# A change to a kernel

A Trainium2 kernel in raw Bass. Each change is traced through the code before it is run; then its result is given, and at the end why.

## The inputs

From the reference program:

~~~python
kernel_name = 'mk_perceiver_d1_seqx_r8_2fc7fd'
~~~

The reference program's inputs, by name, type and shape:

~~~text
x: float32 [64, 32, 256]
ctx_1024: float32 [64, 257, 128]
L0_xattn_Wq: float32 [256, 2048]
L0_xattn_Wk: float32 [128, 2048]
L0_xattn_Wv: float32 [128, 2048]
L0_xattn_Wo: float32 [2048, 256]
L0_xattn_gq: float32 [128]
L0_xattn_gk: float32 [128]
L0_attn_w_qkv: float32 [384, 256]
L0_attn_w_proj: float32 [256, 256]
L0_attn_q_gain: float32 [16]
L0_ffn_Wg: float32 [256, 8]
L0_ffn_W1: float32 [8, 256, 352]
L0_ffn_W3: float32 [8, 256, 352]
L0_ffn_W2: float32 [8, 352, 256]
L0_ffn_sw1: float32 [256, 352]
L0_ffn_sw3: float32 [256, 352]
L0_ffn_sw2: float32 [352, 256]
~~~

## The kernel

This version passes the check below. Parts that the changes do not touch are left out, as marked.

~~~python
from contextlib import ExitStack
import numpy as np
import concourse.bass as bass
from concourse import mybir
F32 = mybir.dt.float32
F16 = mybir.dt.float16
BF16 = mybir.dt.bfloat16
U32 = mybir.dt.uint32
I32 = mybir.dt.int32
ALU = mybir.AluOpType
ACT = mybir.ActivationFunctionType
AX = mybir.AxisListType
P = 128
BATCH, SQ, DIM = 64, 32, 256
SKV, CDIM = 257, 128
H, D = 16, 128
NB = P // SQ
TILES = BATCH // NB
G = H // 4
# ... lines 20 to 22 left out
AH, AKV, AD = 16, 4, 16
QKV = (AH + 2 * AKV) * AD
E, FF = 8, 352
CAP = BATCH * SQ // E
FC = 3
# ... lines 28 to 41 left out
        self.tile = {"fin": TILES - 2, "last": TILES - 1}.get(kind, i)
# ... lines 43 to 46 left out
FIN = Period("fin")
LAST = Period("last")
AHEAD = {"A0", "A1", "A2", "A3", "AN", "gAN", "an", "a0", "a1"}
class Events:
    def __init__(self, sem, unit=1, **names):
        self.sem, self.unit, self.names = sem, unit, names
        names.setdefault("fin", [n for n in names.get("full", ()) if n not in AHEAD])
    def before(self, p):
        start = 0
        for kind, times in KINDS:
            n = len(self.names.get(kind, ()))
            if kind == p.kind:
                return (p.i * n + start) * self.unit
            start += n * times
        raise ValueError(p.kind)
    def at(self, p, name):
        return self.before(p) + (list(self.names[p.kind]).index(name) + 1) * self.unit
    def after(self, p, name):
        return self.at(p, name) + self.unit
    def turn(self, p, name):
        return self.at(p, name) - self.unit
# ... lines 68 to 70 left out
class Chain:
    def __init__(self, eng, sem, counts, name):
        self.eng, self.sem, self.counts, self.name = eng, sem, counts, name
# ... lines 74 to 82 left out
    def leave(self):
        if self.p is not None:
# ... lines 85 to 90 left out
            self.eng.wait_ge(self.sem, self.base + self.n)
            self.seen = self.n
ORDER = {
    "PE": """pt3 K4 o3 K5 f X rk0 K6 Q xt1 K7 qkv QP rx s0 qk sc rk1 s1 rk2 A0 pt0 pv rk3 s2 st pr s3 A1 pt1 o0 xt2 lg
              A2 pos o1 pt2 A3 o2""".split(),
    "ACT": """tl3 ph3 K4 oh3 K5 X K6 Q rk0 xt1 gRQ K7 qkv gqkv gKN1 QP qk e0 rk1 sc rk2 A0 tl0 ph0 pv rk3 e1 e2 A1 tl1
              ph1 xt2 oh0 e3 lg A2 oh1 tl2 ph2 A3 oh2 gAN""".split(),
    "DVE": """dp3 K4 do3 K5 X XL f K6 Q RQ K7 qkv KN1 rq qr rx s0 kn1 sc i0 s1 sm A0 dp0 ys yv s2 i1 s3 pr i2 ln2 A1
              dp1 do0 lg i3 pos A2 do1 dp2 A3 AN an do2""".split(),
# ... lines 100 to 113 stand in the diff
    "DVE": """wk low KL KNL K0 K1 X K2 XL wql K3 gg KN0 kn0 Q W0l wt0 W1l K4 RQ rq wt1 rx M01 wt K5 M23 tw s0 s1 i0 K6 dp0 i1 K7 KN1 kn1 do0 dp1 s2 A0 A1 s3 i2 A2 dp2 do1 i3 do2 A3 AN an""".split(),
    "POOL": """hl h1 h3 h2 h0 rkl X r0 r1 fill cl c0 n0 c1 n1 a0 a1 r2 c2 r3 n2 c3""".split(),
}
def steps_of(engine, p):
# ... lines 118 to 124 stand in the diff
         "pr": "E", "X": "E", "xt2": "D", "Q": BANKS, "lg": "D", "rx": "D", "QP": BANKS, "pos": "D", "W0": BANKS, "W1": BANKS,
         "M01": BANKS, "M23": BANKS, "tw": BANKS, "KL": BANKS, "rkl": "4"}
for _b in range(NB):
    SLOTS |= {f"rk{_b}": "45", f"s{_b}": BANKS, f"pt{_b}": "45D", f"o{_b}": "E"}
for _t in range(TILES):
    SLOTS |= {f"U{_t}": BANK_PAIRS[_t], f"D{_t}": "E"}
for _j in range(8):
    SLOTS |= {f"K{_j}": BANKS, f"A{_j % 4}": BANKS}
def slot_events(sem, slot):
    names = {p.kind: [s for s in steps_of("PE", p) if slot in SLOTS[s]] for p in (PRO, FULL, FIN, LAST)}
    names["expert"] = {"0": ["h"], "1": [], "2": ["h"], "3": [], "4": [], "5": [], "D": ["dn"], "E": ["xt"]}[slot]
    return Events(sem, **names)
def steps_among(engine, p, names):
    return [s for s in steps_of(engine, p) if s in names]
def entries(engine, p, name):
    return steps_among(engine, p, [f"{name}{b}" for b in range(NB)])
def build(nc, t):
    with ExitStack() as ctx:
        def sb(name, shape, dt=F32):
            return ctx.enter_context(nc.sbuf_tensor(name, shape, dt))
        def sem(name):
            return ctx.enter_context(nc.semaphore(name))
        consts = sb("consts_sb", [P, N_CONST])
        at = dict(zip(CONSTS, np.cumsum([0] + [CONSTS[n] for n in CONSTS]).tolist()))
# ... lines 149 to 162 left out
        sw13 = sb("sw13", [P, KC, 2, FC * P])
        sw2 = sb("sw2", [P, FC, DIM])
# ... lines 165 to 177 left out
        rq = sb("rq", [P, NB * G])
# ... lines 179 to 201 left out
        prob = sb("prob", [P, NB, G, SKV])
# ... lines 203 to 214 left out
        qkv = sb("qkv", [P, QKV])
# ... lines 216 to 224 left out
        sc = sb("sc", [P, AH, SQ])
# ... lines 226 to 244 left out
        pos = sb("pos", [P, 1])
# ... lines 246 to 268 left out
        AB = ctx.enter_context(nc.psum_tensor("AB", [P, 4, 512], F32))
        C = ctx.enter_context(nc.psum_tensor("C", [P, 2, 512], F32))
        Db = ctx.enter_context(nc.psum_tensor("Db", [P, 512], F32))
        Eb = ctx.enter_context(nc.psum_tensor("Eb", [P, 512], F32))
# ... lines 273 to 290 left out
        filled = {s: slot_events(sem(f"filled_{s}"), s) for s in BANKS + "45DE"}
        drained = {s: slot_events(sem(f"drained_{s}"), s) for s in BANKS + "45DE"}
# ... lines 293 to 300 left out
        oh_ready = Events(sem("oh_ready"), pro=entries("ACT", PRO, "oh"), full=entries("ACT", FULL, "oh"), last=["oh3"])
# ... lines 302 to 314 left out
        split_ready = Events(sem("split_ready"), pro=steps_among("POOL", PRO, ["hl", "h0", "h1", "h2", "h3", "a0", "a1"]),
                             full=steps_among("POOL", FULL, ["a0", "a1", "h2", "h3"]))
        rk_ready = Events(sem("rk_ready"), pro=steps_among("DVE", PRO, ["KNL", "kn0", "kn1", "an"]),
                          full=steps_among("DVE", FULL, ["kn1", "an"]))
        rqt_ready = Events(sem("rqt_ready"), **fills)
        rq_ready = Events(sem("rq_ready"), **fills)
        chains = ["KN0", "KN1", "RQ", "qkv", "AN"]
        squares_ready = Events(sem("squares_ready"), pro=steps_among("DVE", PRO, chains), full=steps_among("DVE", FULL, chains),
                               last=["qkv"])
        guesses = ["gKN0", "gKN1", "gRQ", "gqkv", "gAN"]
        log_ready = Events(sem("log_ready"), pro=steps_among("ACT", PRO, guesses), full=steps_among("ACT", FULL, guesses),
                           last=["gqkv"])
        guess_ready = Events(sem("guess_ready"), pro=steps_among("ACT", PRO, guesses), full=steps_among("ACT", FULL, guesses),
                             last=["gqkv"])
        high_steps = ["wq0", "wq1", "W0a", "W0b", "W1a", "W1b", "M0a", "M0b", "M1a", "M1b", "X"]
        hi_ready = Events(sem("hi_ready"), pro=steps_among("ACT", PRO, high_steps), full=["X"])
        rkx_ready = Events(sem("rkx_ready"), pro=["last"] + entries("POOL", PRO, "r"), full=entries("POOL", FULL, "r"))
        bias_ready = Events(sem("bias_ready"), pro=entries("DVE", PRO, "s"), full=entries("DVE", FULL, "s"))
        exp_done = Events(sem("exp_done"), pro=entries("ACT", PRO, "e"), full=entries("ACT", FULL, "e"))
        sinv_ready = Events(sem("sinv_ready"), pro=entries("DVE", PRO, "i"), full=entries("DVE", FULL, "i"))
        last_steps = ["c0", "c1", "c2", "c3", "cl"]
        cn_ready = Events(sem("cn_ready"), pro=steps_among("POOL", PRO, last_steps), full=steps_among("POOL", FULL, last_steps))
        ph_ready = [Events(sem(f"ph_ready{k}"), pro=entries("ACT", PRO, "ph"), full=entries("ACT", FULL, "ph"), last=["ph3"])
                    for k in range(KT)]
        p_ready = Events(sem("p_ready"), pro=entries("POOL", PRO, "n"), full=entries("POOL", FULL, "n"), last=["n3"])
        var_ready = Events(sem("var_ready"), pro=["X"], full=["X", "ln1", "ln2"], last=["ln1", "ln2"])
        rstd_ready = Events(sem("rstd_ready"), pro=["X"], full=["X", "ln1", "y", "ln2"], last=["ln1", "y", "ln2"])
        xn_ready = Events(sem("xn_ready"), pro=["X"], full=["X", "ln1", "ln2"], last=["ln1", "ln2"])
        heads_ready = Events(sem("heads_ready"), full=["h"], last=["h"])
        sc_ready = Events(sem("sc_ready"), full=["h"], last=["h"])
        ex_ready = Events(sem("ex_ready"), full=["h"], last=["h"])
        exT_ready = Events(sem("exT_ready"), full=["h"], last=["h"])
        ysq_ready = Events(sem("ysq_ready"), full=["h"], last=["h"])
        yred_ready = Events(sem("yred_ready"), full=["h"], last=["h"])
# ... lines 349 to 356 stand in the diff
        TAG_PARTS = ((0, 2), (2, E))
        start_dve = Events(sem("start_dve"),
                           pro=["ones"] + steps_among("DVE", PRO, ["low", "wt", "gg", "wql", "W0l", "W1l"]))
        rows_in = [sem(f"rows_in{e}") for e in range(E)]
        up_in = [sem(f"up_in{e}") for e in range(E)]
        down_in = [sem(f"down_in{e}") for e in range(E)]
        gathered = [sem(f"gathered{e}") for e in range(E)]
        added = Events(sem("added"), expert=["a0", "a1"])
        put = [sem(f"put{k}") for k in range(4)]
# ... lines 366 to 375 left out
        LATE_LOADS = ((wg[:], d["wg"]), (sw13[:], d["sw13"]), (sw2[:], d["sw2"]))
# ... lines 377 to 380 left out
        ew13 = [x[:, 0:KC * 2 * FC * P].rearrange("p (k w f) -> p k w f", k=KC, w=2) for x in spare]
        turned = [x[:, KC * 2 * FC * P:KC * 2 * FC * P + DIM].rearrange("p (k n) -> p k n", k=KC) for x in spare]
        back = [x[:, KC * 2 * FC * P + DIM:KC * 2 * FC * P + 2 * DIM] for x in spare]
        rkx_words = rkx[:].rearrange("p a k n -> p (a k n)")
        ew2 = [w[:].bitcast(F32)[:, 0:FC * DIM] for w in (wk_hi, wk_lo)] + [rkx_words[:, FC * DIM * k:FC * DIM * (k + 1)] for k in range(2)]
        ew2 = [w.rearrange("p (f n) -> p f n", f=FC) for w in ew2]
# ... lines 387 to 390 left out
        esig = [prob_words[:, FC * CAP * k:FC * CAP * (k + 1)].rearrange("p (f n) -> p f n", f=FC) for k in range(2)]
        usig, uhT = ([own, prob_words[:, at_:at_ + FC * P].rearrange("p (f n) -> p f n", f=FC)]
                     for own, at_ in ((sig, 2 * NB * G * SKV // 4), (hT, 2 * NB * G * SKV // 4 + FC * P)))
        xdT = prob_words[:, 2 * FC * CAP:2 * FC * CAP + KC * CAP].rearrange("p (k n) -> p k n", k=KC)
        ehT = [pT_words[k][:, 0:FC * CAP].rearrange("p (f n) -> p f n", f=FC) for k in range(2)]
        eo = [flat_view(oT[:, 4 * k:4 * k + 4], "p a n", 2) for k in range(4)]
        rest = [x[:, 2 * n:2 * n + 2, :].rearrange("p a n -> p (a n)") for x in (pxT, px) for n in range(8)]
        bank = {s: AB[:, n] for n, s in enumerate(BANKS)} | {"4": C[:, 0], "5": C[:, 1]}
        def turned_of(n):
            return turned[n % 4] if n < TILES - 1 else xn2T
# ... lines 401 to 408 left out
        def all_of(ap):
            return ap.rearrange("p a n -> p (a n)")
# ... lines 411 to 413 left out
        def _(sp):
# ... lines 415 to 428 left out
            def store_halfway(p):
                sp.wait_ge(drained["E"].sem, drained["E"].at(p, "pr"))
                sp.dma_start(d["out"][bass.ds(p.tile * P, P), :], x2[:]).then_inc(x2_out.sem, 16)
                sp.wait_ge(drained["D"].sem, drained["D"].at(p, "xt2"))
                sp.dma_start(turned_rows[bass.ds(p.tile * P, P), :], xn2T[:].rearrange("p k n -> p (k n)")).then_inc(xn2T_out.sem, 16)
            def early_loads(p):
                i = p.early + 1
                sp.wait_ge(xn_ready.sem, xn_ready.at(p, "X"))
# ... lines 437 to 453 left out
                sp.wait_ge(drained["D"].sem, drained["D"].at(p, "f"))
# ... lines 455 to 479 left out
            with sp.Fori(0, TILES - 2) as i:
# ... lines 481 to 483 left out
            p = FIN
# ... lines 485 to 489 left out
            def load_rows():
                sp.wait_ge(scattered.sem, scattered.at(LAST, "scat"))
# ... lines 492 to 499 left out
            sp.wait_ge(filled["3"].sem, filled["3"].at(p, "QP"))
# ... lines 501 to 505 left out
            for e in range(4):
                load_up(e)
            sp.wait_ge(filled["3"].sem, filled["3"].at(p, "K7"))
            for e in range(2):
                load_down(e)
            sp.wait_ge(filled["5"].sem, filled["5"].at(p, "rk3"))
            for e in range(2, 4):
                load_down(e)
            store_halfway(p)
            sp.wait_ge(xn2T_out.sem, xn2T_out.at(p, "o"))
# ... lines 516 to 525 stand in the diff
                    load_back(n + 4)
                if n == 9:
                    load_rows()
            for e in range(4, E):
                q = Period("expert", e - 4)
                sp.wait_ge(filled["2"].sem, filled["2"].at(q, "h"))
                load_up(e)
                sp.wait_ge(filled["D"].sem, filled["D"].at(q, "dn"))
                load_down(e)
            for k in range(4):
                sp.wait_ge(put[k], 2 * 2 * 16)
        @block.tensor
        def _(pe):
# ... lines 539 to 541 left out
            def mm(out, lhsT, rhs, start=True, stop=True):
                return pe.matmul(out, lhsT, rhs, start=start, stop=stop)
            def two_chunks(out, lhsT, rhs):
                mm(out, lhsT[0], rhs[0], stop=False)
                return mm(out, lhsT[1], rhs[1], start=False)
# ... lines 547 to 550 left out
            def keys(p, step, hi, lo, m):
                for n, s in enumerate(BANKS):
# ... lines 553 to 557 left out
                    mm(AB[0:m, n], hi, wk_hi[:, cols], stop=False)
                    mm(AB[0:m, n], hi, wk_lo[:, cols], start=False, stop=False)
                    mm(AB[0:m, n], lo, wk_hi[:, cols], start=False).then_inc(filled[s].sem, 1)
# ... lines 561 to 565 left out
            def step_X(p):
                pe.wait_ge(xn_ready.sem, xn_ready.at(p, "X"))
                if p.kind == "pro":
                    pe.wait_ge(consts_in.sem, consts_in.at(p, "all"))
                start(p, "X")
                turn_chunks(Eb, xn).then_inc(filled["E"].sem, 1)
# ... lines 572 to 577 left out
            def step_Q(p):
                if p.kind == "pro":
                    pe.wait_ge(start_dve.sem, start_dve.at(p, "wql"))
                pe.wait_ge(hi_ready.sem, hi_ready.at(p, "X"))
                for n, s in enumerate(BANKS):
                    pe.wait_ge(drained[s].sem, drained[s].turn(p, "Q"))
# ... lines 584 to 587 left out
                    if n == 0:
                        pe.wait_ge(drained["E"].sem, drained["E"].at(p, "X"))
# ... lines 590 to 592 left out
            def step_QP(p):
                if p.kind == "pro":
                    pe.wait_ge(start_dve.sem, start_dve.at(p, "W1l"))
                for n, s in enumerate(BANKS):
                    pe.wait_ge(drained[s].sem, drained[s].turn(p, "QP"))
# ... lines 598 to 634 left out
            def step_rkl(p):
                pe.wait_ge(rkx_ready.sem, rkx_ready.at(p, "last"))
# ... lines 637 to 655 left out
            def turn_probs(p, b):
# ... lines 657 to 662 left out
                pe.wait_ge(drained["D"].sem, drained["D"].turn(p, f"pt{b}"))
                mm(Db[0:LK, 0:P], plast[:, b], ident16[:]).then_inc(filled["D"].sem, 1)
            def attend(p, b):
# ... lines 666 to 678 left out
                pe.wait_ge(drained["D"].sem, drained["D"].at(p, f"pt{b}"))
                mm(Eb[:], cl_rows[:, b], pTl[:, b % 2], start=False).then_inc(filled["E"].sem, 1)
            def step_f(p):
                pe.wait_ge(oh_ready.sem, oh_ready.at(p, "oh3"))
# ... lines 683 to 686 left out
                pe.wait_ge(drained["E"].sem, drained["E"].at(p, "o3"))
                for h in range(H):
                    ins = mm(Db[:, 0:DIM], o_halves[:, 1, h], wvo_hi[:, h], start=False, stop=h == H - 1)
                ins.then_inc(filled["D"].sem, 1)
            def step_xt1(p):
                pe.wait_ge(xn_ready.sem, xn_ready.at(p, "ln1"))
                start(p, "xt1")
                turn_chunks(Eb, xn1).then_inc(filled["E"].sem, 1)
            def step_rx(p):
                pe.wait_ge(rqt_ready.sem, rqt_ready.at(p, 0))
                start(p, "rx")
                mm(Db[:, 0:NB * H], spread32[:], rqm[:].rearrange("p n m -> p (n m)")).then_inc(filled["D"].sem, 1)
            def step_qkv(p):
                pe.wait_ge(drained["E"].sem, drained["E"].at(p, "xt1"))
                start(p, "qkv")
                two_chunks(Db[:, 0:QKV], [xn1T[:, k] for k in range(KC)],
                           [wqkv[:, k] for k in range(KC)]).then_inc(filled["D"].sem, 1)
            def step_qk(p):
                pe.wait_ge(heads_ready.sem, heads_ready.at(p, "h"))
                for n, s in enumerate("45"):
                    pe.wait_ge(drained[s].sem, drained[s].turn(p, "qk"))
# ... lines 708 to 710 left out
            def step_sc(p):
                for s in "45":
                    pe.wait_ge(drained[s].sem, drained[s].at(p, "qk"))
                for s in BANKS:
                    pe.wait_ge(drained[s].sem, drained[s].turn(p, "sc"))
# ... lines 716 to 724 left out
            def step_pv(p):
# ... lines 726 to 729 left out
                for kv in range(AKV):
                    for b, s in enumerate(BANKS):
                        rows = slice(SQ * b, SQ * (b + 1))
                        ins = mm(AB[SQ * kv:SQ * (kv + 1), b, 0:P], vals[rows, kv], probs[rows, :, kv])
                        if kv == AKV - 1:
                            ins.then_inc(filled[s].sem, 1)
            def step_pr(p):
                for s in BANKS:
                    pe.wait_ge(drained[s].sem, drained[s].at(p, "pv"))
                start(p, "pr")
                for i in range(4):
                    ins = mm(Eb[:, 0:DIM], yT[:, i], wproj[:, i], start=i == 0, stop=i == 3)
                ins.then_inc(filled["E"].sem, 1)
            def step_st(p):
                pe.wait_ge(yred_ready.sem, yred_ready.at(p, "h"))
                start(p, "st")
                mm(Db[:, 0:1], yred, ones[:, 0:1]).then_inc(filled["D"].sem, 1)
            def step_xt2(p):
                pe.wait_ge(xn_ready.sem, xn_ready.at(p, "ln2"))
                start(p, "xt2")
                turn_chunks(Db, xn2).then_inc(filled["D"].sem, 1)
            def step_lg(p):
                pe.wait_ge(drained["D"].sem, drained["D"].at(p, "xt2"))
                start(p, "lg")
                two_chunks(Db[:, 0:E], [xn2T[:, k] for k in range(KC)], [wg[:, k] for k in range(KC)])\
                    .then_inc(filled["D"].sem, 1)
            def up(out, w13, which, xT):
                for f in range(FC):
# ... lines 758 to 760 left out
            def shared_up(p, n):
                if n < TILES - 1:
                    pe.wait_ge(turned_in[n % 4], 16 * (n // 4 + 1))
                else:
                    pe.wait_ge(drained["D"].sem, drained["D"].at(p, "xt2"))
                for w, s in enumerate(BANK_PAIRS[n]):
                    pe.wait_ge(drained[s].sem, drained[s].turn(p, f"U{n}"))
                    up(lambda f: bank[s][:, P * f:P * (f + 1)], sw13, w, turned_of(n)).then_inc(filled[s].sem, 1)
            def step_pos(p):
                pe.wait_ge(onehot_ready.sem, onehot_ready.at(p, "h"))
                start(p, "pos")
                mm(Db[:, 0:E], tri, onehot[:], stop=False)
# ... lines 773 to 782 stand in the diff
            for n in range(TILES):
                steps |= {f"U{n}": (lambda p, n=n: shared_up(p, n)), f"D{n}": (lambda p, n=n: shared_down(p, n))}
            steps["rx"] = step_rx
            steps |= {f"K{j}": (lambda p, j=j: step_K(p, j)) for j in range(8)}
            steps |= {f"A{j}": (lambda p, j=j: step_K(p, j, ahead=True)) for j in range(4)}
            for b in range(NB):
                steps |= {f"rk{b}": (lambda p, b=b: rk_rows(p, b)), f"s{b}": (lambda p, b=b: scores(p, b)),
                          f"pt{b}": (lambda p, b=b: turn_probs(p, b)), f"o{b}": (lambda p, b=b: attend(p, b))}
            steps |= {"M01": lambda p: step_M(p, "M01", 0), "M23": lambda p: step_M(p, "M23", 8), "tw": step_tw,
                      "W0": lambda p: step_W(p, 0), "W1": lambda p: step_W(p, 1), "KL": step_KL, "rkl": step_rkl}
            for step in steps_of("PE", PRO):
                steps[step](PRO)
            pe.wait_ge(weights2_in.sem, weights2_in.at(PRO, "all"))
            with loop(pe) as i:
                p = Period("full", i)
                for step in steps_of("PE", p):
                    steps[step](p)
            for step in steps_of("PE", FIN):
                steps[step](FIN)
            for step in steps_of("PE", LAST):
                steps[step](LAST)
            def expert_turn(p, e):
                pe.wait_ge(rows_in[e], 16)
                pe.wait_ge(drained["E"].sem, drained["E"].turn(p, "xt"))
                for c in range(KC):
                    for a in range(2):
                        ins = pe.transpose(Eb[:, CAP * c + P * a:CAP * c + P * (a + 1)],
                                           xrows[e][:, a, P * c:P * (c + 1)], ident)
                ins.then_inc(filled["E"].sem, 1)
            def expert_up(p, e):
                pe.wait_ge(up_in[e], 16)
                pe.wait_ge(drained["E"].sem, drained["E"].at(p, "xt"))
# ... lines 815 to 818 left out
            def expert_down(p, e):
                pe.wait_ge(down_in[e], 16)
                pe.wait_ge(drained["2"].sem, drained["2"].at(p, "h"))
                pe.wait_ge(drained["D"].sem, drained["D"].turn(p, "dn"))
                for a in range(2):
                    for f in range(FC):
                        ins = mm(Db[:, DIM * a:DIM * (a + 1)], ehT[e % 2][:, f, P * a:P * (a + 1)], ew2[e % 4][:, f],
                                 start=f == 0, stop=f == FC - 1)
                ins.then_inc(filled["D"].sem, 1)
# ... lines 828 to 837 left out
        def _(act):
# ... lines 839 to 849 left out
            def step_QP(p):
                for n, s in enumerate(BANKS):
                    act.wait_ge(filled[s].sem, filled[s].at(p, "QP"))
# ... lines 853 to 855 left out
            def step_X(p):
                act.wait_ge(filled["E"].sem, filled["E"].at(p, "X"))
                nc.scalar.copy(x_hi[:].rearrange("p k n -> p (k n)"), Eb[:, 0:DIM]).then_inc(hi_ready.sem, 1)
# ... lines 859 to 870 left out
                act.wait_ge(filled["E"].sem, filled["E"].at(p, f"o{b}"))
# ... lines 872 to 880 left out
                act.wait_ge(filled["D"].sem, filled["D"].at(p, f"pt{b}"))
# ... lines 882 to 884 left out
                ins.then_inc(drained["D"].sem, 1)
# ... lines 886 to 905 left out
            def exps(p, b):
                act.wait_ge(bias_ready.sem, bias_ready.at(p, f"s{b}"))
                for g in range(G):
                    ins = nc.scalar.activation(prob[:, b, g], prob[:, b, g], ACT.Exp,
                                               bias=nbias[:, b, g:g + 1], scale=rq[:, G * b + g:G * b + g + 1],
                                               accum_out=ssum[:, b, g:g + 1])
                ins.then_inc(exp_done.sem, 1)
            def step_sc(p):
                act.wait_ge(sc_ready.sem, sc_ready.at(p, "h"))
                nc.scalar.activation(all_of(ex), all_of(sc[:]), ACT.Exp).then_inc(ex_ready.sem, 1)
            def sigmoid(p, n, out, x):
                nc.scalar.activation(out, x, ACT.Exp, scale=-1.0).then_inc(sig_exp.sem, 1)
                act.wait_ge(sig_exp.sem, sig_exp.at(p, f"e{n}"))
                nc.scalar.activation(out, out, ACT.Ln, bias=1.0).then_inc(sig_exp.sem, 1)
                act.wait_ge(sig_exp.sem, sig_exp.at(p, f"l{n}"))
                return nc.scalar.activation(out, out, ACT.Exp, scale=-1.0)
            def flat2(x):
                return x[:, :, :].rearrange("p k n -> p (k n)")
# ... lines 924 to 933 stand in the diff
            def step_pv(p):
                for b, s in enumerate(BANKS):
                    act.wait_ge(filled[s].sem, filled[s].at(p, "pv"))
                    ins = nc.scalar.copy(yT.rearrange("p i (b q) -> p b i q", b=NB)[:, b],
                                         AB[:, b, 0:P].rearrange("p (i q) -> p i q", q=SQ))
                    ins.then_inc(drained[s].sem, 1)
                for s in BANKS:
                    act.wait_ge(drained[s].sem, drained[s].at(p, "pv"))
                nc.scalar.activation(all_of(ysq), all_of(yT), ACT.Square).then_inc(ysq_ready.sem, 1)
# ... lines 943 to 948 left out
            def step_xt2(p):
                act.wait_ge(xn2T_out.sem, xn2T_out.before(p))
                drain(p, "xt2", "D", flat2(xn2T), Db[:, 0:DIM])
            def step_qk(p):
                for n, s in enumerate("45"):
                    drain(p, "qk", s, all_of(headsT[:, AKV * n:AKV * (n + 1)]), C[:, n])
            steps = {
                "X": step_X, "QP": step_QP, "Q": lambda p: square_keys(p, "Q", P, qn2),
# ... lines 957 to 959 left out
                "xt1": lambda p: drain(p, "xt1", "E", flat2(xn1T), Eb[:, 0:DIM]),
                "qkv": lambda p: drain(p, "qkv", "D", qkv[:], Db[:, 0:QKV]),
                "qk": step_qk,
                "sc": step_sc,
                "pv": step_pv,
                "xt2": step_xt2,
                "lg": step_lg,
            }
            for n in range(TILES):
                steps[f"U{n}"] = lambda p, n=n: shared_sigmoid(p, n)
            steps |= {f"{k}{j}": (lambda p, k=k, j=j: square_keys(p, f"{k}{j}", P, kn2[:, H * j:H * (j + 1)]))
                      for k, n in (("K", 8), ("A", 4)) for j in range(n)}
            steps |= {"KL": lambda p: square_keys(p, "KL", BATCH, knl), "tw": step_tw,
                      "rkl": lambda p: drain(p, "rkl", "4", flat2(rk_last), C[:, 0, 0:G * BATCH])}
# ... lines 974 to 1001 left out
            def expert_turn(p):
                drain(p, "xt", "E", flat2(xdT), Eb[:])
            def expert_exp(p, e):
                act.wait_ge(filled["0"].sem, filled["0"].at(p, "h"))
                sigmoid(p, "", flat2(esig[e % 2]), PAIR[0].rearrange("p a n -> p (a n)")[:, 0:FC * CAP]).then_inc(sig_ready.sem, 1)
            act.wait_ge(tagged.sem, tagged.at(LAST, "own"))
            for k, (e0, e1) in enumerate(TAG_PARTS):
                act.dma_start(tags[:, e0:e1], tag_rows[CAP * e0:CAP * e1].rearrange("(e p a) c -> p e (a c)", p=P, a=2))                    .then_inc(tags_in[k], 16)
# ... lines 1010 to 1015 left out
        def _(pool):
# ... lines 1017 to 1024 left out
            def split(p, b, ahead=False):
                cols = slice(SKV * b, SKV * (b + 1))
                pool.wait_ge(ctxT_in[b].sem, ctxT_in[b].after(p, 0) if ahead else ctxT_in[b].at(p, 0))
                gate()
                halves(c_hi[:, cols], c_lo[:, cols], ctxT[:, cols])
            def rsqrt(p, name, n):
                if name == "y":
                    pool.wait_ge(drained["D"].sem, drained["D"].at(p, "st"))
# ... lines 1033 to 1036 left out
            def spread(p, b):
                if b >= 2:
                    pool.wait_ge(rk_ready.sem, rk_ready.at(p, "kn1"))
# ... lines 1040 to 1054 left out
            def normalise(p, b):
# ... lines 1056 to 1063 left out
                last = prob[:, b, :, SKV - 1]
# ... lines 1065 to 1067 left out
                pool.tensor_tensor(part[2], last, part[0], ALU.subtract).then_inc(p_ready.sem, 1)
            def split_rows(p, b):
                pool.wait_ge(ctxn_in[b].sem, ctxn_in[b].at(p, 0))
                if p.kind != "pro":
                    pool.wait_ge(filled["E"].sem, filled["E"].at(p, "o3") if b == 3 else filled["E"].before(p))
# ... lines 1073 to 1076 left out
            def split_last(p):
# ... lines 1078 to 1080 left out
                else:
                    pool.wait_ge(filled["E"].sem, filled["E"].at(p, "o3"))
# ... lines 1083 to 1145 left out
            def put_sums(e):
                for a in range(2):
                    pool.wait_ge(added.sem, added.at(Period("expert", e), f"a{a}"))
                    pool.indirect_dma_start(d["out"], token_of(e, a), eo[e % 4][:, a], None, bounds_check=TOKENS - 1,
                                            oob_is_err=False).then_inc(put[e % 4], 16)
            for k in range(4):
                pool.wait_ge(sum_out[k], 16 * len(range(k, TILES - 1, 4)))
# ... lines 1153 to 1164 left out
        def _(dve):
# ... lines 1166 to 1212 left out
            def sums_from_stats(m, stats, tiles, sums):
                st = stats.rearrange("p j n (two s) -> p j (n two) s", two=2)
# ... lines 1215 to 1218 left out
            def key_norms(p, m, n, stats, src, out, event):
                for s in BANKS:
                    dve.wait_ge(drained[s].sem, drained[s].at(p, {"KNL": "KL", "KN0": "K3", "AN": "A3", "KN1": "K7"}[event]))
# ... lines 1222 to 1231 left out
            def step_kn(p, part):
                refined(p, f"KN{part}", all_of(rk[:, NB * part:NB * (part + 1)])).then_inc(rk_ready.sem, 1)
            def step_an(p):
                dve.wait_ge(rkx_ready.sem, rkx_ready.at(p, "r1"))
                refined(p, "AN", all_of(rk[:, 0:NB])).then_inc(rk_ready.sem, 1)
# ... lines 1237 to 1239 left out
            def step_XL(p):
                dve.wait_ge(hi_ready.sem, hi_ready.at(p, "X"))
                V.tensor_tensor(all_of(x_lo[:]), Eb[:, 0:DIM], all_of(x_hi[:]), ALU.subtract)\
                    .then_inc(drained["E"].sem, 1)
            def step_RQ(p):
                for s in BANKS:
                    dve.wait_ge(drained[s].sem, drained[s].at(p, "Q"))
                sums_from_stats(P, qst[:], 1, qn2[:])
                V.tensor_scalar(squares["RQ"][:], qn2[:], 1.0 / (D * WQ_SCALE ** 2), X_EPS, ALU.mult, ALU.add)\
# ... lines 1249 to 1253 left out
            def step_rx(p):
                dve.wait_ge(filled["D"].sem, filled["D"].at(p, "rx"))
                V.tensor_tensor(rqm[:], Db[:, 0:NB * H].rearrange("p (n m) -> p n m", m=4),
                                own_part[:].unsqueeze(1).broadcast_to([P, NB * G, 4]), ALU.mult).then_inc(drained["D"].sem, 1)
                dve.wait_ge(drained["D"].sem, drained["D"].at(p, "rx"))
                V.tensor_reduce(rq[:], rqm[:], AX.X, ALU.add).then_inc(rq_ready.sem, 1)
# ... lines 1260 to 1289 left out
            def step_low(p):
# ... lines 1291 to 1301 left out
                V.tensor_reduce(low_rows[:], ident[:, G:2 * G], AX.X, ALU.add, negate=True).then_inc(start_dve.sem, 1)
# ... lines 1303 to 1339 left out
            def step_gg(p):
# ... lines 1341 to 1343 left out
                V.tensor_scalar(all_of(wkg[:]), all_of(wkg[:]), gg[:, 0:1], None, ALU.mult).then_inc(start_dve.sem, 1)
            def step_tw(p):
                dve.wait_ge(filled["2"].sem, filled["2"].at(p, "tw"))
                V.tensor_copy(all_of(wproj[:, 0:2]), AB[:, 2]).then_inc(drained["2"].sem, 1)
                dve.wait_ge(filled["3"].sem, filled["3"].at(p, "tw"))
                V.tensor_copy(all_of(wproj[:, 2:4]), AB[:, 3]).then_inc(drained["3"].sem, 1)
# ... lines 1350 to 1377 left out
                                       o_halves[:, 0, :, rows], ALU.mult, ALU.subtract).then_inc(drained["E"].sem, 1)
            def step_f(p):
                dve.wait_ge(filled["D"].sem, filled["D"].at(p, "f"))
                dve.wait_ge(xres_in.sem, xres_in.before(p))
                V.scalar_tensor_tensor(x1[:], Db[:, 0:DIM], 1.0 / WVO_SCALE, xres[:], ALU.mult, ALU.add)\
                    .then_inc(drained["D"].sem, 1)
                dve.wait_ge(drained["D"].sem, drained["D"].at(p, "f"))
                layer_norm(p, "ln1", 0, x1[:], xn1[:])
            NR = NQK * AD
            def step_qkv(p):
                dve.wait_ge(drained["D"].sem, drained["D"].at(p, "qkv"))
# ... lines 1389 to 1391 left out
                V.tensor_scalar(squares["qkv"][:], qkn[:], 1.0 / AD, A_EPS, ALU.mult, ALU.add).then_inc(squares_ready.sem, 1)
# ... lines 1393 to 1415 left out
            def step_sc(p):
                for m, s in enumerate(BANKS):
                    dve.wait_ge(filled[s].sem, filled[s].at(p, "sc"))
                    V.tensor_tensor(sc[:, AKV * m:AKV * (m + 1)], AB[:, m, 0:P].rearrange("p (kv n) -> p kv n", n=SQ),
                                    causal.unsqueeze(1).broadcast_to([P, AKV, SQ]), ALU.add).then_inc(drained[s].sem, 1)
                for s in BANKS:
                    dve.wait_ge(drained[s].sem, drained[s].at(p, "sc"))
                step(V.tensor_reduce(scm[:], sc[:], AX.X, ALU.max))
                V.tensor_tensor(sc[:], sc[:], scm[:].unsqueeze(2).broadcast_to([P, AH, SQ]), ALU.subtract)\
                    .then_inc(sc_ready.sem, 1)
            def step_sm(p):
                dve.wait_ge(ex_ready.sem, ex_ready.at(p, "h"))
                by_key = all_of(ex).rearrange("p (h k) -> p h k", k=SQ)
                step(V.tensor_reduce(psum[:], by_key, AX.X, ALU.add))
                step(V.reciprocal(prec[:], psum[:]))
                step(V.tensor_tensor(by_key, by_key, prec[:].unsqueeze(2).broadcast_to([P, AH, SQ]), ALU.mult))
                V.transpose(all_of(exT), all_of(ex)).then_inc(exT_ready.sem, 1)
# ... lines 1433 to 1436 left out
            def step_yv(p):
                dve.wait_ge(filled["D"].sem, filled["D"].at(p, "st"))
                V.tensor_scalar(var[:, 1:2], Db[:, 0:1], 1.0 / DIM, A_EPS, ALU.mult, ALU.add).then_inc(drained["D"].sem, 1)
            def step_pr(p):
                dve.wait_ge(filled["E"].sem, filled["E"].at(p, "pr"))
                dve.wait_ge(rstd_ready.sem, rstd_ready.at(p, "y"))
                dve.wait_ge(x2_out.sem, x2_out.before(p))
                V.scalar_tensor_tensor(x2[:], Eb[:, 0:DIM], rstd[:, 1:2], x1[:], ALU.mult, ALU.add)\
                    .then_inc(drained["E"].sem, 1)
                dve.wait_ge(drained["E"].sem, drained["E"].at(p, "pr"))
            def step_ln2(p):
                layer_norm(p, "ln2", 3, x2[:], xn2[:], free=lambda: dve.wait_ge(scattered.sem, scattered.before(p)))
            def step_lg(p):
                dve.wait_ge(filled["D"].sem, filled["D"].at(p, "lg"))
                step(V.tensor_reduce(lmax[:], Db[:, 0:E], AX.X, ALU.max))
                V.tensor_scalar(lgs[:], Db[:, 0:E], lmax[:, 0:1], None, ALU.subtract).then_inc(drained["D"].sem, 1)
                dve.wait_ge(drained["D"].sem, drained["D"].at(p, "lg"))
                gate()
                own.mark(V.max(top8[:], lgs[:]))
                own.settle()
                gate()
                step(V.max_index(idx8[:], top8[:], lgs[:]))
                step(V.tensor_copy(eidx[:], idx8[:, 0:1]))
# ... lines 1460 to 1470 stand in the diff
            def shared_sum(p, n):
                dve.wait_ge(filled["E"].sem, filled["E"].at(p, f"D{n}"))
                if n < TILES - 1:
                    dve.wait_ge(back_in[n % 4], 16 * (n // 4 + 1))
                V.tensor_tensor(back_of(n), back_of(n), Eb[:, 0:DIM], ALU.add).then_inc(drained["E"].sem, 1)
            def step_pos(p):
                dve.wait_ge(filled["D"].sem, filled["D"].at(p, "pos"))
                dve.wait_ge(onehot_ready.sem, onehot_ready.at(p, "h"))
                V.tensor_tensor_reduce(posx[:], Db[:, 0:E], onehot[:], 1.0, 0.0, ALU.mult, ALU.add, pos[:])\
                    .then_inc(drained["D"].sem, 1)
                dve.wait_ge(drained["D"].sem, drained["D"].at(p, "pos"))
# ... lines 1482 to 1485 left out
                V.scalar_tensor_tensor(flat[:], eidx[:], float(CAP), pos[:], ALU.mult, ALU.add)
                step(V.tensor_scalar(lmax[:], pos[:], float(CAP), float(2 * E * CAP), ALU.is_ge, ALU.mult))
# ... lines 1488 to 1490 left out
            steps = dict(X=step_X, XL=step_XL, Q=lambda p: key_stats(p, "Q", P, qst), RQ=step_RQ,
                         wql=step_wql, W0l=lambda p: step_Wl(p, 0), W1l=lambda p: step_Wl(p, 1), f=step_f, qkv=step_qkv, sc=step_sc, sm=step_sm, ys=step_ys, yv=step_yv,
                         pr=step_pr, ln2=step_ln2, lg=step_lg, pos=step_pos,
                         KN0=lambda p: step_KN(p, 0), KN1=lambda p: step_KN(p, 1), kn0=lambda p: step_kn(p, 0), kn1=lambda p: step_kn(p, 1),
                         rq=step_rq, rx=step_rx, qr=step_qr,
# ... lines 1496 to 1498 left out
            for n in range(TILES):
                steps |= {f"U{n}": (lambda p, n=n: shared_hidden(p, n)), f"D{n}": (lambda p, n=n: shared_sum(p, n))}
# ... lines 1501 to 1506 left out
            def tile(p):
                if p.kind != "pro":
                    own.enter(p)
                for name in steps_of("DVE", p):
# ... lines 1511 to 1514 left out
            with dve.Fori(0, (TILES - 2) // UNROLL) as i:
# ... lines 1516 to 1519 left out
            def expert_hidden(p, e):
                n = FC * CAP
                hidden, sig_ = all_of(ehT[e % 2]), all_of(esig[e % 2])
                dve.wait_ge(sig_ready.sem, sig_ready.at(p, "h"))
                V.tensor_tensor(hidden, all_of(PAIR[0])[:, 0:n], sig_, ALU.mult).then_inc(drained["0"].sem, 1)
                dve.wait_ge(drained["0"].sem, drained["0"].at(p, "h"))
                dve.wait_ge(filled["2"].sem, filled["2"].at(p, "h"))
                V.tensor_tensor(hidden, hidden, all_of(PAIR[1])[:, 0:n], ALU.mult).then_inc(drained["2"].sem, 1)
# ... lines 1528 to 1532 left out
                dve.wait_ge(filled["D"].sem, filled["D"].at(p, "dn"))
# ... lines 1534 to 1537 left out
                V.memset(junk[:], 0.0).then_inc(drained["D"].sem, 1)
# ... lines 1539 to 1602 left out
~~~

## The check

Each version is built for the chip and then run in the instruction-level simulator with its race detector on. The run must end, and the outputs must be finite and agree with the reference within bounds. A version can fail by a data race, a semaphore race, a deadlock, NaN or inf, wrong values, a read of memory that it has not written, or a refusal by the build. The simulator fills memory that was never written with NaN and refuses most reads of bytes that still belong to an earlier tile.

## Change 1, to the kernel above

~~~diff
--- before.py
+++ after.py
@@ -100,14 +100,29 @@
     "POOL": """n3 h2 h3 tg X r0 ln1 r1 c1 c0 c3 r2 a0 n0 a1 r3 c2 cl y n1 ln2 n2 scat""".split(),
 }
 BANK_PAIRS = ["01", "23", "01", "23", "45"] + ["01", "23"] * 6
+FIN_ORDER = {
+    "PE": """pt3 K4 o3 K5 f X rk0 K6 Q xt1 K7 qkv QP rx s0 qk sc rk1 s1 rk2 U0 pt0 pv rk3 s2 st pr s3 pt1 D0 o0 U1
+              xt2 lg pos D1 o1 U2 pt2 o2""".split(),
+    "ACT": """tl3 ph3 K4 oh3 K5 X K6 Q rk0 xt1 gRQ K7 qkv gqkv gKN1 QP qk e0 rk1 sc rk2 tl0 ph0 U0 pv rk3 e1 e2 tl1
+              ph1 xt2 oh0 e3 lg U1 oh1 tl2 ph2 U2 oh2""".split(),
+    "DVE": """dp3 K4 do3 K5 X XL f K6 Q RQ K7 qkv KN1 rq qr rx s0 kn1 sc i0 s1 sm dp0 U0 ys yv s2 i1 s3 pr i2 ln2
+              dp1 D0 do0 lg i3 U1 pos D1 do1 dp2 U2 do2""".split(),
+    "POOL": [s for s in ORDER["POOL"] if s not in AHEAD],
+}
 LAST_ORDER = {
-    "PE": """U0 pt3 U1 o3 f D0 U2 xt1 D1 qkv U3 D2 qk sc U4 D3 pv U5 st pr D4 U6 xt2 lg D5 U7 pos D6 U8 D7 U9 D8 U10 D9
+    "PE": """pt3 D2 o3 U3 f U4 xt1 D3 qkv U5 D4 qk sc U6 D5 pv U7 st pr D6 U8 xt2 lg D7 U9 pos D8 U10 D9
              U11 D10 U12 D11 U13 D12 U14 D13 U15 D14 D15""".split(),
-    "ACT": """tl3 ph3 U0 oh3 U1 xt1 U2 qkv gqkv U3 qk sc U4 pv U5 xt2 U6 lg U7 U8 U9 U10 U11 U12 U13 U14 U15""".split(),
-    "DVE": """dp3 U0 do3 f U1 D0 qkv U2 D1 qr U3 D2 sc sm U4 D3 ys yv pr ln2 U5 D4 lg U6 D5 pos U7 D6 U8 D7 U9 D8
+    "ACT": """tl3 ph3 oh3 U3 U4 xt1 qkv gqkv U5 qk sc U6 pv U7 xt2 U8 lg U9 U10 U11 U12 U13 U14 U15""".split(),
+    "DVE": """dp3 D2 do3 U3 f U4 D3 qkv U5 D4 qr sc sm U6 D5 ys yv pr ln2 U7 D6 lg U8 D7 pos U9 D8
               U10 D9 U11 D10 U12 D11 U13 D12 U14 D13 U15 D14 D15""".split(),
     "POOL": """n3 tg ln1 y ln2 scat""".split(),
 }
+def of(step):
+    return FIN if step in FIN_ORDER["PE"] else LAST
+def hidden_set(n):
+    return 0 if of(f"U{n}") is FIN else n % 2
+def user_before(n):
+    return n - 1 if of(f"U{n}") is FIN else n - 2
 START_ORDER = {
     "PE": """KL K0 K1 K2 X K3 rkl Q W0 W1 K4 QP rx M01 K5 M23 tw rk0 s0 rk1 s1 K6 pt0 K7 pt1 o0 s2 rk2 A0 rk3 A1 s3 o1 A2 pt2 o2 A3""".split(),
     "ACT": """KL K0 wq0 K1 wq1 K2 X K3 gKN0 rkl Q W0a W0b W1a W1b K4 gRQ QP M0a M0b K5 M1a M1b tw rk0 e0 rk1 e1 K6 ph0 tl0 K7 gKN1 ph1 tl1 oh0 rk2 e2 A0 rk3 A1 oh1 e3 A2 ph2 tl2 oh2 A3 gAN""".split(),
@@ -118,7 +133,7 @@
     if p.kind == "pro":
         return START_ORDER[engine]
     if p.kind == "fin":
-        return [s for s in ORDER[engine] if s not in AHEAD]
+        return FIN_ORDER[engine]
     return (LAST_ORDER if p.kind == "last" else ORDER)[engine]
 BANKS = "0123"
 SLOTS = {"f": "D", "xt1": "E", "qkv": "D", "qk": "45", "sc": BANKS, "pv": BANKS, "st": "D",
@@ -349,8 +364,10 @@
         gate_ready = Events(sem("gate_ready"), full=["h"], last=["h"])
         onehot_ready = Events(sem("onehot_ready"), full=["h"], last=["h"])
         slot_ready = Events(sem("slot_ready"), full=["h"], last=["h"])
-        sig_ready = Events(sem("sig_ready"), last=[f"U{n}" for n in range(TILES)], expert=["h"])
-        sig_exp = Events(sem("sig_exp"), last=[f"{k}{n}" for n in range(TILES) for k in "el"], expert=["e", "l"])
+        sig_ready = Events(sem("sig_ready"), fin=[f"U{n}" for n in range(TILES) if of(f"U{n}") is FIN],
+                           last=[f"U{n}" for n in range(TILES) if of(f"U{n}") is LAST], expert=["h"])
+        sig_exp = Events(sem("sig_exp"), fin=[f"{k}{n}" for n in range(TILES) if of(f"U{n}") is FIN for k in "el"],
+                         last=[f"{k}{n}" for n in range(TILES) if of(f"U{n}") is LAST for k in "el"], expert=["e", "l"])
         scattered = Events(sem("scattered"), 16, pro=["zeros"], full=["scat"], last=["scat"])
         tagged = Events(sem("tagged"), 16, pro=["fill"], full=["tg"], last=["tg", "own"])
         tags_in = [sem(f"tags_in{k}") for k in range(2)]
@@ -516,10 +533,10 @@
             sp.wait_ge(x2_out.sem, x2_out.at(p, "o"))
             for n in range(TILES):
                 s = BANK_PAIRS[n][1]
-                sp.wait_ge(filled[s].sem, filled[s].at(LAST, f"U{n}"))
+                sp.wait_ge(filled[s].sem, filled[s].at(of(f"U{n}"), f"U{n}"))
                 if n + 4 < TILES - 1:
                     load_turned(n + 4)
-                sp.wait_ge(drained["E"].sem, drained["E"].at(LAST, f"D{n}"))
+                sp.wait_ge(drained["E"].sem, drained["E"].at(of(f"D{n}"), f"D{n}"))
                 sp.dma_start(d["out"][n * P:(n + 1) * P, :], back_of(n)).then_inc(sum_out[n % 4] if n < TILES - 1 else last_out, 16)
                 if n + 4 < TILES - 1:
                     sp.wait_ge(sum_out[n % 4], 16 * (n // 4 + 1))
@@ -773,10 +790,10 @@
                 mm(Db[:, 0:E], ones[:], seen[:], start=False).then_inc(filled["D"].sem, 1)
             def shared_down(p, n):
                 s = BANK_PAIRS[n][1]
-                pe.wait_ge(drained[s].sem, drained[s].at(p, f"U{n}"))
+                pe.wait_ge(drained[s].sem, drained[s].at(of(f"U{n}"), f"U{n}"))
                 start(p, f"D{n}")
                 for f in range(FC):
-                    ins = mm(Eb[:, 0:DIM], uhT[n % 2][:, f], sw2[:, f], start=f == 0, stop=f == FC - 1)
+                    ins = mm(Eb[:, 0:DIM], uhT[hidden_set(n)][:, f], sw2[:, f], start=f == 0, stop=f == FC - 1)
                 ins.then_inc(filled["E"].sem, 1)
             steps = dict(X=step_X, Q=step_Q, QP=step_QP, f=step_f, xt1=step_xt1, qkv=step_qkv, qk=step_qk,
                          sc=step_sc, pv=step_pv, pr=step_pr, st=step_st, xt2=step_xt2, lg=step_lg, pos=step_pos)
@@ -924,10 +941,11 @@
             def shared_sigmoid(p, n):
                 s = BANK_PAIRS[n][0]
                 act.wait_ge(filled[s].sem, filled[s].at(p, f"U{n}"))
-                if n >= 2:
-                    s2 = BANK_PAIRS[n - 2][0]
-                    act.wait_ge(drained[s2].sem, drained[s2].at(p, f"U{n - 2}"))
-                sigmoid(p, n, flat2(usig[n % 2]), bank[s][:, 0:FC * P]).then_inc(sig_ready.sem, 1)
+                m = user_before(n)
+                if m >= 0:
+                    s2 = BANK_PAIRS[m][0]
+                    act.wait_ge(drained[s2].sem, drained[s2].at(of(f"U{m}"), f"U{m}"))
+                sigmoid(p, n, flat2(usig[hidden_set(n)]), bank[s][:, 0:FC * P]).then_inc(sig_ready.sem, 1)
             def step_lg(p):
                 act.wait_ge(drained["D"].sem, drained["D"].at(p, "lg"))
                 nc.scalar.activation(lgx[:], lgs[:], ACT.Exp, accum_out=esum[:]).then_inc(gate_ready.sem, 1)
@@ -1460,11 +1478,12 @@
                 V.tensor_tensor(onehot[:], iota8, eidx[:, 0:1].broadcast_to([P, E]), ALU.is_equal).then_inc(onehot_ready.sem, 1)
             def shared_hidden(p, n):
                 first, second = BANK_PAIRS[n]
-                hidden, n_cols = all_of(uhT[n % 2]), FC * P
+                hidden, n_cols = all_of(uhT[hidden_set(n)]), FC * P
                 dve.wait_ge(sig_ready.sem, sig_ready.at(p, f"U{n}"))
-                if n >= 2:
-                    dve.wait_ge(filled["E"].sem, filled["E"].at(p, f"D{n - 2}"))
-                V.tensor_tensor(hidden, bank[first][:, 0:n_cols], all_of(usig[n % 2]), ALU.mult).then_inc(drained[first].sem, 1)
+                m = user_before(n)
+                if m >= 0:
+                    dve.wait_ge(filled["E"].sem, filled["E"].at(of(f"D{m}"), f"D{m}"))
+                V.tensor_tensor(hidden, bank[first][:, 0:n_cols], all_of(usig[hidden_set(n)]), ALU.mult).then_inc(drained[first].sem, 1)
                 dve.wait_ge(drained[first].sem, drained[first].at(p, f"U{n}"))
                 dve.wait_ge(filled[second].sem, filled[second].at(p, f"U{n}"))
                 V.tensor_tensor(hidden, hidden, bank[second][:, 0:n_cols], ALU.mult).then_inc(drained[second].sem, 1)
~~~

### Trace

1. Hunks in order.
- H1 adds `FIN_ORDER` (PE, ACT and DVE gain U0, U1, U2; PE and DVE gain D0, D1), reshuffles `LAST_ORDER` (U3..U15, D2..D15), and adds `of`, `hidden_set`, `user_before`.
- H2: `steps_of` returns `FIN_ORDER` for "fin".
- H3: `sig_ready` and `sig_exp` get a `fin` list and a shorter `last` list.
- H4: the SP store loop waits on `filled`/`drained["E"]` in the period of each step.
- H5: `shared_down` waits `drained[s].at(of(...))` and reads `uhT[hidden_set(n)]`.
- H6: `shared_sigmoid` uses `user_before` and `usig[hidden_set(n)]`.
- H7: `shared_hidden` does the same for `uhT` and the `filled["E"]` wait.

2. Names and counts. TILES = 64/4 = 16. `of("U0..U2")` and `of("D0","D1")` give FIN; D2 gives LAST, and D2 stands in LAST on PE and DVE. PE LAST holds U3..U15 and D2..D15; DVE the same; ACT U3..U15. No step is missing or doubled. `setdefault("fin", ...)` does not replace the explicit `fin` of `sig_ready`. `sig_ready` counts 3 in FIN (U0=1, U1=2, U2=3), U3=4 in LAST. `sig_exp` is e0 l0 e1 l1 e2 l2 = 6, then e3=7. `sigmoid` increments in that order on ACT. The counts agree.

3. Other Events with a default `fin` list are the `full` list without AHEAD. Does FIN keep the relative order? ACT e, oh, ph and guesses keep full's order (e0 e1 e2 e3; oh3 oh0 oh1 oh2); DVE s, i, kn and chains likewise; POOL is filtered as before. `slot_events` reads `steps_of("PE", FIN)`, so the banks pick up the U and D steps by themselves.

4. Banks in FIN. Banks 0,1 on PE: ... QP s0 sc s1 U0 pv s2 s3 U2. Banks 2,3: ... s1 pv s2 s3 U1. `shared_up` waits `drained[s].turn(p, f"U{n}")`, so U0 waits for s1's drain, and DVE has s1 before U0. pv is drained by ACT and U0 by DVE; could the two increments swap? The pv fill comes after the turn on U0's drain, provided pv's start waits its turn as the other steps do; those lines are left out. The relative drain order then holds in every bank.

5. Deadlock in FIN, first part. PE: U0 pt0 pv. ACT: tl0 ph0 U0 pv. DVE: s1 sm dp0 U0 ys. DVE dp0 and ACT tl0 need pt0, which PE reaches because U0 only needs s1's drain and `turned_in[0]`. DVE U0 needs ACT U0, which follows ph0. The pv of PE needs DVE U0, and ACT's pv is after ACT U0. No cycle.

6. FIN, second part. PE: pr s3 pt1 D0 o0 U1 xt2 lg pos D1 o1 U2 pt2 o2. Slot E: pr D0 o0 D1 o1 o2. DVE: pr i2 ln2 dp1 D0 do0 lg i3 U1 pos D1 do1 dp2 U2 do2 drains it in that order. ACT xt2 precedes oh0; does PE reach xt2 without do0? U1 needs only s3's drain and `turned_in[1]`, xt2 needs ln2, so yes. ACT: oh0 e3 lg U1; lg needs DVE lg, which follows do0, fed by oh0. D1 needs `drained["3"]` of U1, and DVE U1 precedes DVE pos; PE pos needs only the onehot from DVE lg. ACT tl2 ph2 precede U2 while PE has U2 before pt2, and U2 does not wait on them. Closed.

7. SP supply. U0 to U2 need `turned_in[0..2]`, D0, D1 need `back_in`. The SP's loop in the diff loads only n+4. Where the first four loads are is in left-out lines; the printed lines from `load_up` down to the loop contain none, so they stand before `store_halfway(p)`, at the latest in the block after `filled["3"].at(p, "QP")`. PE has QP before U0. `store_halfway(FIN)` waits for pr and xt2 of FIN, which need only turned 0 and 1 and, through D0 before o0, back 0. Hence no SP-PE cycle. The wait on `filled["1"].at(FIN,"U0")` before `load_turned(4)` covers the last read of turned[0], since `up` for the second bank increments last. n=4's U4 in LAST waits 32 on `turned_in[0]`, which SP supplies at n=0.

8. Scratch set 0 in FIN. Does U1 overwrite the sigmoid while DVE reads it? ACT U1 waits `drained["0"].at(FIN,"U0")`, incremented by the only DVE read of `usig`. Does DVE U1 overwrite `uhT[0]` while D0 reads it? It waits `filled["E"].at(FIN,"D0")`. U2 waits on U1 (bank 2) and D1. The second multiply waits on `drained[first]` before rereading `hidden`.

9. The handover to LAST. U3 uses set 1, `user_before(3)` = 1: not a user of set 1, merely an extra wait already met. U4 uses set 0; the last user is U2, `user_before(4)` = 2: ACT waits `drained["0"].at(FIN,"U2")`, DVE waits `filled["E"].at(LAST,"D2")`. PE D2 is second in LAST, before U4. U5 waits on U3 and D3, set 1. Matching from there on.

10. Set 1 lies in prob words 2056 + 768 = up to 2824, and batch 2 of prob is 2056..3083. Does attention still use that? Pool's n2 is in FIN, before n3 on Pool in LAST; ACT takes U3 only after ph3 and oh3, which drain pt3, built from n3's parts. `xdT` ends at 1536 + 512 = 2048. No overlap. Set 0 is `sig` and `hT`, whose declarations are left out; they are named `own`, and they were already live beside sc and pv in LAST.

11. Deadlock in LAST. PE: pt3 D2 o3 U3 f U4 xt1 D3 qkv U5 D4 qk sc U6 D5 pv U7 st pr D6 U8 xt2 lg D7 U9 pos D8. Slot E: D2 o3 xt1 D3 D4 D5 pr D6 D7; the drains are DVE D2, do3, ACT xt1, DVE D3 D4 D5 pr D6 D7: same. Slots 4,5: pt3 U4 qk; `step_qk` waits the turn after U4, drained by DVE before qr. ACT U5 follows gqkv, which needs DVE qkv, before DVE U5. pv's start needs DVE U6, fed by ACT U6, before ACT pv. U7 on banks 0,1 follows pv. DVE ln2 U7 D6 lg against ACT U7 xt2 U8 lg: ACT U8 needs only U6's drain. DVE pos precedes U9, and PE pos needs only the onehot. No cycle.

12. SP in LAST: n=3 waits `filled["3"].at(LAST,"U3")` and supplies U7; n=4 waits `filled["5"]` of U4 and supplies U8; n=9 waits scat, which follows PE pos, before D9. Rows of tile 14 are stored and waited for before the loop. The stores wait on `drained["E"]` of the matching D.

13. Legality. Weights: PE waits `weights2_in` "all" before its loop, and `wg`, in the same `LATE_LOADS` as `sw13` and `sw2`, is already used by lg in every tile. Operand forms on ACT and DVE are the old ones with one PSUM input each; the Trainium skill on PSUM bars two PSUM tensor inputs on VectorE, and `usig`/`hidden` are SBUF. PE writes to banks the other engines read are kept apart by turn and drain waits, as that page's bank rule asks.

14. No fault is found. The riskiest access is set 0's reuse from U2 (FIN) to U4 (LAST), closed by `dve.wait_ge(filled["E"].sem, filled["E"].at(of(f"D{m}"), f"D{m}"))` with m = 2. What remains is left-out code: the backing of `sig` and `hT`, and the first four loads. The forecast is a pass.

Verdict before the run: it passes the check (chance of passing: 86 in 100).

### Result

The version passed the check.

## Why change 1 passed

A near version failed with a data race:

~~~text
RaceCondition: Single-core race (core 0)
WRITE(prob) without proper synchronization with prior op READ(prob) which is Pool instruction #1323, but this WRITE is only synchronized with Pool instructions through #1315.
Prior Instruction I-4757 :  PL TensorTensor out=[dt.float16@plast_set+32:[[48, 128], [1, 4]]] in=[dt.float32@prob_set+2312:[[4112, 128], [257, 4]], dt.float16@plast_set+24:[[48, 128], [1, 4]]] op=AluOpType.subtract  update:S[p_ready]++1
Current Instruction I-3960 : ACT Activation wait:S[filled_2]>=261 out=[dt.float32@prob_set+2056:[[4112, 128], [1, 384]]] in=[dt.float32@AB_set+1024:[[2048, 128], [1, 384]], 0, -1, 0] func=ActivationFunctionType.Exp  update:S[sig_exp]++1
~~~

From that version to this one:

~~~diff
--- before.py
+++ after.py
@@ -120,4 +120,8 @@
 def of(step):
     return FIN if step in FIN_ORDER["PE"] else LAST
+def hidden_set(n):
+    return 0 if of(f"U{n}") is FIN else n % 2
+def user_before(n):
+    return n - 1 if of(f"U{n}") is FIN else n - 2
 START_ORDER = {
     "PE": """KL K0 K1 K2 X K3 rkl Q W0 W1 K4 QP rx M01 K5 M23 tw rk0 s0 rk1 s1 K6 pt0 K7 pt1 o0 s2 rk2 A0 rk3 A1 s3 o1 A2 pt2 o2 A3""".split(),
@@ -790,5 +794,5 @@
                 start(p, f"D{n}")
                 for f in range(FC):
-                    ins = mm(Eb[:, 0:DIM], uhT[n % 2][:, f], sw2[:, f], start=f == 0, stop=f == FC - 1)
+                    ins = mm(Eb[:, 0:DIM], uhT[hidden_set(n)][:, f], sw2[:, f], start=f == 0, stop=f == FC - 1)
                 ins.then_inc(filled["E"].sem, 1)
             steps = dict(X=step_X, Q=step_Q, QP=step_QP, f=step_f, xt1=step_xt1, qkv=step_qkv, qk=step_qk,
@@ -938,8 +942,9 @@
                 s = BANK_PAIRS[n][0]
                 act.wait_ge(filled[s].sem, filled[s].at(p, f"U{n}"))
-                if n >= 2:
-                    s2 = BANK_PAIRS[n - 2][0]
-                    act.wait_ge(drained[s2].sem, drained[s2].at(of(f"U{n - 2}"), f"U{n - 2}"))
-                sigmoid(p, n, flat2(usig[n % 2]), bank[s][:, 0:FC * P]).then_inc(sig_ready.sem, 1)
+                m = user_before(n)
+                if m >= 0:
+                    s2 = BANK_PAIRS[m][0]
+                    act.wait_ge(drained[s2].sem, drained[s2].at(of(f"U{m}"), f"U{m}"))
+                sigmoid(p, n, flat2(usig[hidden_set(n)]), bank[s][:, 0:FC * P]).then_inc(sig_ready.sem, 1)
             def step_lg(p):
                 act.wait_ge(drained["D"].sem, drained["D"].at(p, "lg"))
@@ -1474,9 +1479,10 @@
             def shared_hidden(p, n):
                 first, second = BANK_PAIRS[n]
-                hidden, n_cols = all_of(uhT[n % 2]), FC * P
+                hidden, n_cols = all_of(uhT[hidden_set(n)]), FC * P
                 dve.wait_ge(sig_ready.sem, sig_ready.at(p, f"U{n}"))
-                if n >= 2:
-                    dve.wait_ge(filled["E"].sem, filled["E"].at(of(f"D{n - 2}"), f"D{n - 2}"))
-                V.tensor_tensor(hidden, bank[first][:, 0:n_cols], all_of(usig[n % 2]), ALU.mult).then_inc(drained[first].sem, 1)
+                m = user_before(n)
+                if m >= 0:
+                    dve.wait_ge(filled["E"].sem, filled["E"].at(of(f"D{m}"), f"D{m}"))
+                V.tensor_tensor(hidden, bank[first][:, 0:n_cols], all_of(usig[hidden_set(n)]), ALU.mult).then_inc(drained[first].sem, 1)
                 dve.wait_ge(drained[first].sem, drained[first].at(p, f"U{n}"))
                 dve.wait_ge(filled[second].sem, filled[second].at(p, f"U{n}"))
~~~

Set 1 of the sigmoid and hidden scratch lies in the attention probabilities. `2 * NB * G * SKV // 4` is 2056, so `usig[1]` fills words 2056 to 2439 of `prob` and `uhT[1]` 2440 to 2823. Batch 2 of `prob` is 2056 to 3083.

In `FIN_ORDER`, ACT runs U1 before `tl2 ph2`, and nothing before U1 tells ACT that Pool has finished n2. The near version used `usig[n % 2]`, so U1 took set 1. The message names that pair: the Exp from bank 2 (`AB_set+1024`) writes 384 words at 2056, while Pool's last subtract of n2 reads from 2312 = 2056 + 256 at step 257. ACT was synchronised with Pool through #1315 only, and the read is #1323. The deciding rule is the message's: a write needs synchronisation with the prior read.

`return 0 if of(f"U{n}") is FIN else n % 2` keeps U0 to U2 on `sig` and `hT`. Since they now share one set, `user_before` gives n - 1, and the waits on `drained[s2]` and `filled["E"]` order each reuse.

Set 1 is first written at U3 in LAST. ACT has by then passed `tl2` and `tl3`, which wait for pt2 and pt3; PE's link from pt to n through `p_ready` is in left-out lines, likely the same as for attention itself.

On a chip. No chip run of this version is shown, and a pass in the simulator leaves that open.

The trace in hindsight. The forecast was right. Step 10 decided it, by placing set 1 over batch 2 of `prob` and ordering U3 after n2; step 8 closed the reuse of set 0. It did not say that U1 in FIN would have raced on set 1, though its numbers imply it.

Step 10 has one false phrase: "ph3 and oh3, which drain pt3". `oh3` waits on `filled["E"]` for o3; on ACT the waits on pt3 belong to `tl3` (slot D) and `ph3` (slots 4 and 5). Step 11's "ACT U8 needs only U6's drain" is too narrow: `shared_sigmoid` also waits on U8's fill, and on banks 2 and 3 that fill takes its turn after pv, which ACT drains earlier, so the conclusion stands.

Steps 4 and 7 rested on left-out lines (pv's start, the first four loads), as did the backing of `sig` and `hT`. The pass settles these for the checker.

To carry over. When work moves to an earlier period and its scratch aliases a live buffer, compute the alias in words and check that the writing engine has waited for the last reader there; if the work is given another set, recheck who used that set just before.
